# A change to a kernel

A Trainium2 kernel in Tile. Each change is traced through the code before it is run; then its result is given, and at the end why.

## The kernel

This version passes the check below. Parts that the changes do not touch are left out, as marked.

~~~python
import math
from contextlib import ExitStack
import concourse.bass as bass
import concourse.tile as tile
from concourse import mybir
from concourse._compat import with_exitstack
F32 = mybir.dt.float32
I32 = mybir.dt.int32
AF = mybir.ActivationFunctionType
ALU = mybir.AluOpType
AX = mybir.AxisListType
PSUM = bass.MemoryType.PSUM
DRAM = bass.MemoryType.DRAM
# ... lines 14 to 21 stand in the diff
NB = 3
CH = 512
EPS = 1e-5
def _rows(ap, n, width):
    return bass.AP(tensor=ap.tensor, offset=ap.offset, ap=[[0, n], [1, width]])
@with_exitstack
def gnn_mix_moe_kernel(ctx: ExitStack, tc: tile.TileContext, a: dict, out: bass.AP):
    nc = tc.nc
    N = a["x"].shape[0]
    T = a["src_t"].shape[1]
# ... lines 32 to 38 stand in the diff
        return min(CH, N - c * CH)
# ... lines 40 to 94 stand in the diff
            nc.scalar.dma_start(t_, src)
            return t_
        w_g1 = load("w_g1", [P, 2, 2 * MUL], a["W_g1"].rearrange("(k p) f -> p k f", p=P))
        w_g2 = load("w_g2", [P, 2, 2 * MUL], a["W_g2"].rearrange("(k p) f -> p k f", p=P))
        b_g1 = load("b_g1", [P, 2], a["b_g1"])
        b_g2 = load("b_g2", [P, 2], a["b_g2"])
# ... lines 101 to 105 left out
        b_nd0 = load("b_nd0", [P, MUL], _rows(a["b_nd0"], P, MUL))
        w_s1 = load("w_s1", [P, 2, HID], a["W_s1"][0 : 2 * MUL, :].rearrange("(k p) f -> p k f", p=P))
        w_v = load("w_v", [P, 4, D], a["W_v"].rearrange("(k p) f -> p k f", p=P))
        w_out = load("w_out", [P, 4, D], a["W_out"].rearrange("(k p) f -> p k f", p=P))
        b_add = load("b_add", [P, D], _rows(a["b_out"], P, D))
# ... lines 111 to 119 left out
        for s, name in enumerate(("W_qT", "W_kT")):
            wt = load(name, [P, 4, D], a[name].rearrange("(k p) f -> p k f", p=P), work, "wide")
            wr = w.tile([P, 4, NH * FD], F32, name=f"w_r{s}")
            for k2 in range(2):
                ps = psum.tile([P, 2, NH * FD], F32, name="ps_r", tag="mm")
                for kk in range(2):
                    kb = 2 * k2 + kk
                    for hp in range(4):
                        nc.tensor.matmul(
                            ps[:, kk, hp * 2 * FD : (hp + 1) * 2 * FD],
                            wt[:, hp, kb * P : (kb + 1) * P], r2, start=True, stop=True,
                        )
                nc.vector.tensor_copy(wr[:, 2 * k2 : 2 * k2 + 2, :], ps)
# ... lines 133 to 167 stand in the diff
            cols = slice(c * CH, c * CH + m)
            sq = work.tile([P, 3, CH], F32, name="sq", tag="wide")
# ... lines 170 to 176 stand in the diff
            hT = work.tile([P, 2, CH], F32, name="hT", tag="pair")
            for f in range(2):
                ps = psum.tile([P, CH], F32, name="ps_g1", tag="mm")
                nc.tensor.matmul(ps[:, :m], w_g1[:, 0, f * P : (f + 1) * P], xT[:, 0, cols], start=True, stop=False)
                nc.tensor.matmul(ps[:, :m], w_g1[:, 1, f * P : (f + 1) * P], n1[:, cols], start=False, stop=True)
                with tc.issue_after(rooted.ins):
                    nc.scalar.activation(hT[:, f, :m], ps[:, :m], AF.Silu, bias=b_g1[:, f : f + 1])
            xg = work.tile([P, 4, CH], F32, name="xg", tag="wide")
            for f in range(2):
                ps = psum.tile([P, CH], F32, name="ps_g2", tag="mm")
                for k in range(2):
                    nc.tensor.matmul(
                        ps[:, :m], w_g2[:, k, f * P : (f + 1) * P], hT[:, k, :m], start=(k == 0), stop=(k == 1)
                    )
                if f == 0:
                    nc.vector.tensor_scalar(xg[:, 0, :m], ps[:, :m], b_g2[:, 0:1], None, op0=ALU.add)
# ... lines 193 to 197 left out
            ps = psum.tile([P, CH], F32, name="ps_p0", tag="mm")
# ... lines 199 to 201 left out
            for t in tiles_of(c):
# ... lines 203 to 205 left out
                ps = psum.tile([P, HID + 3 * MUL], F32, name="ps_p1", tag="mm")
                nc.tensor.matmul(ps[:n, :HID], p0[:, lo : lo + n], w_s1p, start=True, stop=True)
                for b in range(3):
                    nc.tensor.matmul(
                        ps[:n, HID + b * P : HID + (b + 1) * P], xT[:, 1 + b, t * P : t * P + n], w_pre1,
                        start=True, stop=True,
                    )
                nc.scalar.copy(r[:n, : HID + 3 * MUL], ps[:n])
                ps = psum.tile([P, D], F32, name="ps_nd", tag="mm")
                for b in range(4):
                    nc.tensor.matmul(
                        ps[:n, b * P : (b + 1) * P], xg[:, b, lo : lo + n], w_nd0 if b == 0 else w_nd1,
                        start=True, stop=True,
                    )
                x0 = HID + 3 * MUL
                nc.vector.tensor_add(r[:n, x0 : x0 + MUL], ps[:n, :MUL], b_nd0[:n])
                nc.scalar.copy(r[:n, x0 + MUL :], ps[:n, MUL:])
# ... lines 223 to 229 stand in the diff
            mapped = nc.scalar.activation(e, e, AF.Exp)
            nc.vector.scalar_tensor_tensor(dst, ps, 0.0, e, op0=ALU.max, op1=ALU.add)
            return mapped
        GH = 4
        KVW = GH * HD + GH
        ps_kv = [psum_z.tile([P, GH * HD + 1], F32, name=f"ps_kv{g}") for g in range(2)]
        for t in range(NT):
            n = tn(t)
            rows = slice(t * P, t * P + n)
            ps_k = psum.tile([P, NH * FD], F32, name="ps_k", tag="mm")
            for k in range(4):
                nc.tensor.matmul(ps_k[:n], xT[:, k, rows], w_rk[:, k, :], start=(k == 0), stop=(k == 3))
            ps_v = psum.tile([P, D], F32, name="ps_v", tag="mm")
            for k in range(4):
                nc.tensor.matmul(ps_v[:n], xT[:, k, rows], w_v[:, k, :], start=(k == 0), stop=(k == 3))
# ... lines 245 to 262 left out
        for c in range(NCH):
            m = cn(c)
            cols = slice(c * CH, c * CH + m)
            qf = work.tile([P, 2, CH], F32, name="qf", tag="pair")
            for g in range(2):
                ps = psum.tile([P, CH], F32, name="ps_q", tag="mm")
                for k in range(4):
                    nc.tensor.matmul(
                        ps[:, :m], w_rq[:, k, g * P : (g + 1) * P], xT[:, k, cols], start=(k == 0), stop=(k == 3)
                    )
                mapped = feature_map(qf[:, g, :m], ps[:, :m], P, m)
            for t in tiles_of(c):
                n = tn(t)
                lo = t * P - c * CH
                ps = psum_z.tile([P, 2, 512], F32, name="ps_z")
                for g in range(2):
                    nc.tensor.matmul(ps[:n, g, :KVW], qf[:, g, lo : lo + n], kv[:, g, :], start=True, stop=True)
                rn = work.tile([P, 2, GH, 1], F32, name="rn")
                nc.vector.tensor_scalar(rn[:n, :, :, 0], ps[:n, :, GH * HD : KVW], 1e-6, None, op0=ALU.add)
                nc.vector.reciprocal(rn[:n], rn[:n])
                z = work.tile([P, 2, GH, HD], F32, name="z", tag="one")
                nc.vector.tensor_mul(
# ... lines 285 to 290 stand in the diff
                    nc.tensor.transpose(pt[:, b, :n], zf[:n, b * P : (b + 1) * P], ident[:n, :n])
                zT = work.tile([P, 4, P], F32, name="zT")
                nc.scalar.copy(zT[:, :, :n], pt[:, :, :n])
# ... lines 294 to 426 stand in the diff
        w_o0 = w.tile([P, MUL], F32, name="w_o0")
        nc.scalar.dma_start(w_o0, a["W_o0"])
        w_o1 = w.tile([P, MUL], F32, name="w_o1")
        nc.scalar.dma_start(w_o1, a["W_o1"])
        last = [(c + 2) * P - 1 for c in range(3)]
        w_gate = w.tile([P, 3, NE], F32, name="w_gate")
        for c in range(3):
            nc.scalar.dma_start(w_gate[:, c, :], _rows(a["Wg"][last[c] : last[c] + 1, :], P, NE))
        b_gate = w.tile([P, NE], F32, name="b_gate")
        nc.scalar.dma_start(b_gate, _rows(a["bg"], P, NE))
        b_h = w.tile([P, NE * NL * 4], F32, name="b_h")
# ... lines 438 to 463 stand in the diff
        xs = dram.tile([N, D], F32, name="xs")
        mv = w.tile([P, NT, 2], F32, name="mv3")
        nc.vector.memset(mv, 1.0)
        rs = w.tile([P, NT], F32, name="rs3")
        f3 = w.tile([P, NT, 3], F32, name="f3")
# ... lines 469 to 481 stand in the diff
                for b in range(4):
# ... lines 483 to 489 stand in the diff
            nc.scalar.activation(rs, mv[:, :, 1], AF.Sqrt, bias=eps)
            nc.vector.reciprocal(rs, rs)
            for c in range(3):
                nc.vector.tensor_sub(f3[:, :, c], base[:, :, last[c]], mv[:, :, 0])
                nc.vector.tensor_mul(f3[:, :, c], f3[:, :, c], rs)
            def over_e(v):
                return v.unsqueeze(2).to_broadcast([P, NT, NE])
            def over_t(v):
                return v.unsqueeze(1).to_broadcast([P, NT, NE])
# ... lines 499 to 505 left out
            def first_largest(g, k):
                top = w.tile([P, NT], F32, name=f"top{k}")
                nc.vector.tensor_reduce(top, g, AX.X, ALU.max)
                hot = w.tile([P, NT, NE], F32, name=f"hot{k}")
                nc.vector.tensor_tensor(hot, g, over_e(top), op=ALU.is_equal)
                nc.vector.tensor_mul(hot, hot, over_t(order))
                at = w.tile([P, NT], F32, name=f"at{k}")
# ... lines 513 to 526 left out
            ps_c = psum.tile([P, NT, NE], F32, name="ps_c", tag="mm")
            nc.tensor.matmul(ps_c, after, both, start=True, stop=True)
            ps_n = psum.tile([P, NT, NE], F32, name="ps_n", tag="mm")
# ... lines 530 to 538 left out
            held = w.tile([P, NE, NT], F32, name="held")
            nc.vector.tensor_copy(held, ps_n.rearrange("p t e -> p e t"))
            upto = w.tile([P, NE, NT], F32, name="upto")
# ... lines 542 to 548 left out
            tiles = w.tile([P, NE], F32, name="tiles")
            nc.vector.tensor_reduce(tiles, more, AX.X, ALU.add)
            first = w.tile([P, NE], F32, name="first")
# ... lines 552 to 559 left out
            slot = w.tile([P, 2, NT], F32, name="slot")
# ... lines 561 to 563 left out
            slot_i = w.tile([P, 2, NT], I32, name="slot_i")
            nc.vector.tensor_copy(slot_i, slot)
            at_i = w.tile([P, 2, NT], I32, name="at_i")
# ... lines 567 to 571 left out
            begun = w.tile([P, NS, NE], F32, name="begun")
# ... lines 573 to 581 left out
            same = w.tile([P, NS], F32, name="same")
# ... lines 583 to 595 left out
            for k in range(2):
                for t0 in range(0, NT, 5):
                    ts = slice(t0, t0 + 5)
# ... lines 599 to 618 left out
            share = w.tile([P, NS], F32, name="share")
            nc.vector.tensor_copy(share, ps_i[:, 1, :])
            of = w.tile([P, NS], F32, name="of")
            nc.vector.tensor_scalar(of, ps_i[:, 0, :], -1.0, 0.0, op0=ALU.add, op1=ALU.max)
            in_at = w.tile([P, NS], I32, name="in_at")
            nc.vector.tensor_copy(in_at, of)
            none = w.tile([P, NS], F32, name="none")
            nc.vector.tensor_scalar(none, ps_i[:, 0, :], 0.0, float(2 * NT * P), op0=ALU.is_equal, op1=ALU.mult)
            nc.vector.tensor_add(none, none, of)
            out_at = w.tile([P, NS], I32, name="out_at")
            nc.vector.tensor_copy(out_at, none)
# ... lines 630 to 636 stand in the diff
            nc.vector.tensor_mul(part, hot2, over_e(pr[:, 1, :]))
            nc.vector.tensor_add(mask, mask, part)
            for t in range(NT):
                n = tn(t)
                pm = psum.tile([NE, P], F32, name="ps_m", tag="mm")
                nc.tensor.matmul(pm[:, :n], mask[:n, t, :], ident[:n, :n], start=True, stop=True)
                mT = work.tile([NE, P], F32, name="mT")
                nc.scalar.copy(mT[:, :n], pm[:, :n])
                pb = psum.tile([P, D], F32, name="ps_b", tag="mm")
                nc.tensor.matmul(pb[:n], mT[:, :n], b_o, start=True, stop=True)
                nc.vector.tensor_add(base[:n, t, :], base[:n, t, :], pb[:n])
                nc.scalar.dma_start(out[t * P : t * P + n, :], base[:n, t, :])
        hp = c3.enter_context(tc.tile_pool(name="hp", bufs=3))
        def gather(dst, src, at, j, bound):
            nc.gpsimd.indirect_dma_start(
                out=dst, out_offset=None, in_=src,
                in_offset=bass.IndirectOffsetOnAxis(ap=at[:, j : j + 1], axis=0),
# ... lines 654 to 663 left out
        def transposed(xg):
            ps = psum_y.tile([P, 4, P], F32, name="ps_x", tag="x")
# ... lines 666 to 676 left out
        for j in range(NS):
# ... lines 678 to 683 left out
            bias = hp.tile([P, NL * 4], F32, name="bias")
# ... lines 685 to 688 left out
            for l in range(NL):
                pss = [psum.tile([P, P], F32, name=f"ps_f{f}", tag="mm") for f in range(4)]
# ... lines 691 to 695 left out
                h2 = hp.tile([P, 4, P], F32, name="h")
# ... lines 697 to 730 left out
def _lay_out(inputs):
# ... lines 732 to 736 left out
    E = i["src"].shape[0]
    T = -(-E // (P * G)) * G
# ... lines 739 to 751 left out
        "src_t": by_tile(i["src"]),
        "dst_t": by_tile(i["dst"]),
        "src_row": padded(i["src"]),
        "sh_t": by_tile(i["edge_attr_4"]),
# ... lines 756 to 793 left out
~~~

## The check

Each version is built for the chip and then run in the instruction-level simulator with its race detector on. The run must end, and the outputs must be finite and agree with the reference within bounds. A version can fail by a data race, a semaphore race, a deadlock, NaN or inf, wrong values, a read of memory that it has not written, or a refusal by the build. The simulator fills memory that was never written with NaN and refuses most reads of bytes that still belong to an earlier tile. Tile gives a tile its slot at its first write; tiles of one tag take their slots in the order in which the code first writes them, while other ready work may be reordered; a deadlock over slots is found when the kernel is built.

## Change 1, to the kernel above

~~~diff
--- before.py
+++ after.py
@@ -14,8 +14,10 @@
 P = 128
 D = 512
 MUL = 128
+PR = 2
 G = 4
-NACC = 2
+REC = 40
+CT = 28
 HID = 32
 NH, HD, FD = 8, 64, 32
 NE, NL = 8, 3
@@ -32,7 +34,8 @@
     NT = (N + P - 1) // P
     NCH = (N + CH - 1) // CH
     NS = (2 * N - NE) // P + NE
-    NPAD = (N + P + P - 1) // P * P
+    NPR = (T * P - NT) // (PR * P) + NT
+    NQ = (NPR * PR + G - 1) // G
     def tn(t):
         return min(P, N - t * P)
     def cn(c):
@@ -40,55 +43,170 @@
     def tiles_of(c):
         return range(c * CH // P, c * CH // P + (cn(c) + P - 1) // P)
     const = ctx.enter_context(tc.tile_pool(name="const", bufs=1))
-    keep = ctx.enter_context(tc.tile_pool(name="keep", bufs=1))
     dram = ctx.enter_context(tc.tile_pool(name="dram", bufs=1, space=DRAM))
-    base = keep.tile([P, NT, D], F32, name="base")
-    nc.vector.memset(base[:, NT - 1, :], 0.0)
-    for t in range(NT):
-        nc.sync.dma_start(base[: tn(t), t, :], a["x"][t * P : t * P + tn(t), :])
     jp = const.tile([P, P], I32, name="jp")
     nc.gpsimd.iota(jp, pattern=[[1, P]], base=0, channel_multiplier=-1)
     ident = const.tile([P, P], F32, name="ident")
     nc.vector.tensor_scalar(ident, jp, 0.0, None, op0=ALU.is_equal)
-    before = const.tile([P, P], F32, name="before")
-    nc.vector.tensor_scalar(before, jp, 0.0, None, op0=ALU.is_lt)
+    after = const.tile([P, P], F32, name="after")
+    nc.vector.tensor_scalar(after, jp, 0.0, None, op0=ALU.is_gt)
+    ones = const.tile([P, P], F32, name="ones")
+    nc.vector.memset(ones, 1.0)
     eps = const.tile([P, 1], F32, name="eps")
     nc.vector.memset(eps, EPS)
     half = const.tile([P, 1], F32, name="half")
     nc.vector.memset(half, 0.5)
+    pair_tile = const.tile([P, NPR], I32, name="pair_tile")
     rows_d = dram.tile([N, HID + 3 * MUL], F32, name="rows_d")
     rows_s = dram.tile([N, 3 * MUL + D], F32, name="rows_s")
-    acc = [dram.tile([NPAD, D], F32, name=f"acc{k}") for k in range(NACC)]
+    recs = dram.tile([NQ * G * P, REC], F32, name="recs")
     w_rows = [dram.tile([NE * P, 4 * D], F32, name=f"w_rows{l}") for l in range(NL + 1)]
-    def layer_norm_stats(pool):
-        mv = pool.tile([P, NT, 2], F32, name="mv")
-        nc.vector.memset(mv, 1.0)
-        for t in range(NT):
-            n = tn(t)
-            st = pool.tile([P, 6], F32, name="bn", bufs=3)
-            nc.vector.bn_stats(st[:n], base[:n, t, :])
-            nc.vector.bn_aggr(mv[:n, t, :], st[:n])
-        rs = pool.tile([P, NT], F32, name="rs")
-        nc.scalar.activation(rs, mv[:, :, 1], AF.Sqrt, bias=eps)
-        nc.vector.reciprocal(rs, rs)
-        return mv, rs
-    def normalise(dst, t, mv, rs):
-        n = tn(t)
+    def counted(pool, name, pattern, shape, base=0, channel=0):
+        i_ = pool.tile(shape, I32, name=f"{name}_i")
+        nc.gpsimd.iota(i_, pattern=pattern, base=base, channel_multiplier=channel)
+        f_ = pool.tile(shape, F32, name=name)
+        nc.vector.tensor_copy(f_, i_)
+        return f_
+    def waits_for(ins, other):
+        tc.add_manual_dep(
+            ins.ins, other.ins.name,
+            mybir.DependencyInfo(mybir.DependencyClass.Sync, mybir.DependencyReason.DATA),
+            reason="rows at places known on the chip alone",
+        )
+    lane = counted(const, "lane", [[1, P]], [P, P])
+    with ExitStack() as c1:
+        srt = c1.enter_context(tc.tile_pool(name="srt", bufs=1))
+        chk = c1.enter_context(tc.tile_pool(name="chk", bufs=2))
+        w = c1.enter_context(tc.tile_pool(name="w1", bufs=1))
+        psum = c1.enter_context(tc.tile_pool(name="psum1", bufs=4, space=PSUM))
+        c0 = c1.enter_context(ExitStack())
+        psum_h = c0.enter_context(tc.tile_pool(name="psum_h", bufs=2, space=PSUM))
+        tmp = c0.enter_context(tc.tile_pool(name="tmp", bufs=1))
+        to_i = srt.tile([P, T], I32, name="to_i")
+        nc.sync.dma_start(to_i, a["src_t"])
+        of_i = srt.tile([P, T], I32, name="of_i")
+        nc.sync.dma_start(of_i, a["dst_t"])
+        w_f1 = srt.tile([P, HID], F32, name="w_f1")
+        for r in range(4):
+            nc.sync.dma_start(w_f1[r * HID : (r + 1) * HID, :], a["W_f1"])
+        sh = srt.tile([P, T, 4], F32, name="sh")
+        nc.sync.dma_start(sh, a["sh_t"])
+        zw = NQ * G * REC // 10
+        zero = tmp.tile([P, zw], F32, name="zero")
+        nc.vector.memset(zero, 0.0)
+        flat = recs.rearrange("s f -> (s f)")
+        cleared = [
+            nc.gpsimd.dma_start(
+                flat[k * P * zw : (k + 1) * P * zw].rearrange("(p f) -> p f", p=P), zero
+            )
+            for k in range(10)
+        ]
+        in_tile_i = tmp.tile([P, T], I32, name="in_tile_i")
+        nc.vector.tensor_single_scalar(in_tile_i, to_i, 7, op=ALU.arith_shift_right)
+        in_tile = tmp.tile([P, T], F32, name="in_tile")
+        nc.vector.tensor_copy(in_tile, in_tile_i)
+        to_f = tmp.tile([P, T], F32, name="to_f")
+        nc.vector.tensor_copy(to_f, to_i)
+        local = srt.tile([P, T], F32, name="local")
+        nc.vector.scalar_tensor_tensor(local, in_tile, -float(P), to_f, op0=ALU.mult, op1=ALU.add)
+        one_t = tmp.tile([P, T], F32, name="one_t")
+        nc.vector.memset(one_t, 1.0)
+        hot = tmp.tile([P, NT, T], F32, name="hot")
+        upto = tmp.tile([P, NT, T], F32, name="upto")
+        for b in range(NT):
+            nc.vector.tensor_scalar(hot[:, b, :], in_tile, float(b), None, op0=ALU.is_equal)
+            nc.vector.tensor_tensor_scan(
+                upto[:, b, :], one_t, hot[:, b, :], 0.0, op0=ALU.mult, op1=ALU.add
+            )
+        sums = tmp.tile([P, NT], F32, name="sums")
+        nc.vector.tensor_copy(sums, upto[:, :, T - 1])
+        ps_c = psum.tile([P, NT], F32, name="ps_c", tag="mm")
+        nc.tensor.matmul(ps_c, after, sums, start=True, stop=True)
+        ps_n = psum.tile([P, NT], F32, name="ps_n", tag="mm")
+        nc.tensor.matmul(ps_n, ones, sums, start=True, stop=True)
+        many_i = tmp.tile([P, NT], I32, name="many_i")
+        nc.vector.tensor_scalar(many_i, ps_n, float(PR * P - 1), None, op0=ALU.add)
+        nc.vector.tensor_single_scalar(many_i, many_i, 8, op=ALU.arith_shift_right)
+        many = tmp.tile([P, NT], F32, name="many")
+        nc.vector.tensor_copy(many, many_i)
+        first = srt.tile([P, NT], F32, name="first")
+        nc.vector.tensor_tensor_scan(first, one_t[:, :NT], many, 0.0, op0=ALU.mult, op1=ALU.add)
+        nc.vector.tensor_sub(first, first, many)
+        from_ = tmp.tile([P, NT], F32, name="from_")
+        nc.vector.scalar_tensor_tensor(from_, first, float(PR * P), ps_c, op0=ALU.mult, op1=ALU.add)
+        nc.vector.tensor_single_scalar(from_, from_, -1.0, op=ALU.add)
+        for b in range(NT):
+            nc.vector.scalar_tensor_tensor(
+                upto[:, b, :], upto[:, b, :], from_[:, b : b + 1], hot[:, b, :], op0=ALU.add, op1=ALU.mult
+            )
+        slot = tmp.tile([P, T], F32, name="slot")
+        nc.vector.tensor_reduce(slot, upto.rearrange("p b t -> p t b"), AX.X, ALU.add)
+        slot_i = tmp.tile([P, T], I32, name="slot_i")
+        nc.vector.tensor_copy(slot_i, slot)
+        at_i = srt.tile([P, T], I32, name="at_i")
         nc.vector.tensor_scalar(
-            dst[:n], base[:n, t, :], mv[:n, t, 0:1], rs[:n, t : t + 1],
-            op0=ALU.subtract, op1=ALU.mult,
+            at_i, slot_i, P - 1, 2, op0=ALU.bitwise_and, op1=ALU.logical_shift_left
         )
-    def transpose_rows(dst, src, t, psum):
-        n = tn(t)
-        ps = psum.tile([P, 4, P], F32, name="ps_t", tag="mm")
-        for b in range(4):
-            nc.tensor.transpose(ps[:, b, :n], src[:n, b * P : (b + 1) * P], ident[:n, :n])
-        nc.scalar.copy(dst[:, :, t * P : t * P + n], ps[:, :, :n])
-    with ExitStack() as c1:
-        w = c1.enter_context(tc.tile_pool(name="w1", bufs=1))
+        which = tmp.tile([P, T], I32, name="which")
+        nc.vector.tensor_scalar(
+            which, slot_i, 7, G - 1, op0=ALU.arith_shift_right, op1=ALU.bitwise_and
+        )
+        nc.vector.tensor_tensor(at_i, at_i, which, op=ALU.bitwise_or)
+        nc.vector.tensor_single_scalar(which, slot_i, -G * P, op=ALU.bitwise_and)
+        nc.vector.tensor_tensor(at_i, at_i, which, op=ALU.bitwise_or)
+        placed = []
+        fresh = None
+        for c in range(T // CT):
+            ts = slice(c * CT, (c + 1) * CT)
+            ea = chk.tile([P, CT // 4 * P], F32, name="ea")
+            for r in range(4):
+                e0 = (c * CT + r * (CT // 4)) * P
+                nc.sync.dma_start(
+                    ea[r * HID : (r + 1) * HID, :], a["edge_attr"][:, e0 : e0 + CT // 4 * P]
+                )
+            rec = chk.tile([P, CT, REC], F32, name="rec")
+            reci = rec.bitcast(I32)
+            nc.vector.tensor_copy(rec[:, :, 0:4], sh[:, ts, :])
+            nc.vector.tensor_copy(reci[:, :, 4], of_i[:, ts])
+            nc.vector.tensor_copy(reci[:, :, 5], to_i[:, ts])
+            nc.vector.tensor_copy(rec[:, :, 6], local[:, ts])
+            nc.vector.memset(rec[:, :, 7], 0.0)
+            for h in range(2):
+                ps = psum_h.tile([P, 2, 512], F32, name="ps_h1")
+                for i in range(CT // 4):
+                    for r in range(2):
+                        rows = slice((2 * h + r) * HID, (2 * h + r + 1) * HID)
+                        nc.tensor.matmul(
+                            ps[:, r, i * HID : (i + 1) * HID], ea[rows, i * P : (i + 1) * P], w_f1[rows, :],
+                            start=True, stop=True,
+                        )
+                cw = CT // 4 * HID
+                sp = chk.tile([P, 2, cw], F32, name="sp1")
+                nc.scalar.activation(sp, ps[:, :, :cw], AF.Abs)
+                nc.scalar.activation(sp, sp, AF.Exp, scale=-1.0)
+                fresh = nc.scalar.activation(sp, sp, AF.Ln, bias=half, scale=0.5)
+                for r in range(2):
+                    i0 = (2 * h + r) * (CT // 4)
+                    nc.vector.scalar_tensor_tensor(
+                        rec[:, i0 : i0 + CT // 4, 8:], ps[:, r, :cw].rearrange("p (i f) -> p i f", f=HID), 0.0,
+                        sp[:, r, :].rearrange("p (i f) -> p i f", f=HID), op0=ALU.max, op1=ALU.add,
+                    )
+            for i in range(CT):
+                t = c * CT + i
+                put = nc.gpsimd.indirect_dma_start(
+                    out=recs[:, :], out_offset=bass.IndirectOffsetOnAxis(ap=at_i[:, t : t + 1], axis=0),
+                    in_=rec[:, i, :], in_offset=None,
+                )
+                placed.append(put)
+        for put in placed:
+            for z in cleared:
+                waits_for(put, z)
+            tc.declare_no_dep(put.ins, group="put", reason="edges have places of their own")
+            tc.add_to_no_dep_group("put", put.ins)
+        c0.close()
+        lnp = c1.enter_context(tc.tile_pool(name="lnp", bufs=4))
         big = c1.enter_context(tc.tile_pool(name="big1", bufs=1))
         work = c1.enter_context(tc.tile_pool(name="work1", bufs=2))
-        psum = c1.enter_context(tc.tile_pool(name="psum1", bufs=4, space=PSUM))
         psum_z = c1.enter_context(tc.tile_pool(name="psum_z", bufs=1, space=PSUM))
         def load(name, shape, src, pool=w, tag=None):
             t_ = pool.tile(shape, F32, name=name, tag=tag or name)
@@ -133,35 +251,35 @@
             w_r.append(wr)
         w_rq, w_rk = w_r
         xT = big.tile([P, 4, N], F32, name="xT")
-        mv, rs = layer_norm_stats(w)
         for t in range(NT):
             n = tn(t)
+            rows = slice(t * P, t * P + n)
+            x = lnp.tile([P, D], F32, name="x")
+            nc.sync.dma_start(x[:n], a["x"][rows, :])
+            st = lnp.tile([P, 6], F32, name="bn")
+            nc.vector.bn_stats(st[:n], x[:n])
+            mv = lnp.tile([P, 2], F32, name="mv")
+            nc.vector.bn_aggr(mv[:n], st[:n])
+            rs = lnp.tile([P, 1], F32, name="rs")
+            nc.scalar.activation(rs[:n], mv[:n, 1:2], AF.Ln, bias=eps[:n])
+            fresh = nc.scalar.activation(rs[:n], rs[:n], AF.Exp, scale=-0.5)
             xn = work.tile([P, D], F32, name="xn")
-            normalise(xn, t, mv, rs)
-            added = nc.gpsimd.tensor_add(base[:n, t, :], base[:n, t, :], b_add[:n])
-            nc.vector.tensor_add(base[:n, t, :], base[:n, t, :], xn[:n])
-            transpose_rows(xT, xn, t, psum)
-        zero = w.tile([P, 2 * D], F32, name="zero")
-        nc.gpsimd.memset(zero, 0.0)
-        with tc.issue_after(added.ins):
-            for k in range(NACC):
-                r0 = N if k == 0 else 0
-                while r0 < NPAD:
-                    left = NPAD - r0
-                    n, r = (min(2 * P, left), 2) if left % 2 == 0 else (1, 1)
-                    nc.gpsimd.dma_start(
-                        acc[k][r0 : r0 + n, :].rearrange("(p r) d -> p (r d)", r=r),
-                        zero[: n // r, : r * D],
-                    )
-                    r0 += n
-        with tc.issue_after(added.ins):
-            for e in range(NE):
-                for l in range(NL + 1):
-                    src = a["Wh"][e, l] if l < NL else a["Wo"][e]
-                    nc.gpsimd.dma_start(
-                        w_rows[l][e * P : (e + 1) * P, :].rearrange("p (k f) -> p k f", k=4),
-                        src.rearrange("(k p) f -> p k f", p=P),
-                    )
+            nc.vector.tensor_scalar(
+                xn[:n], x[:n], mv[:n, 0:1], rs[:n], op0=ALU.subtract, op1=ALU.mult
+            )
+            nc.vector.tensor_add(x[:n], x[:n], xn[:n])
+            nc.sync.dma_start(out[rows, :], x[:n])
+            ps = psum.tile([P, 4, P], F32, name="ps_t", tag="mm")
+            for b in range(4):
+                nc.tensor.transpose(ps[:, b, :n], xn[:n, b * P : (b + 1) * P], ident[:n, :n])
+            nc.scalar.copy(xT[:, :, rows], ps[:, :, :n])
+        for e in range(NE):
+            for l in range(NL + 1):
+                src = a["Wh"][e, l] if l < NL else a["Wo"][e]
+                nc.sync.dma_start(
+                    w_rows[l][e * P : (e + 1) * P, :].rearrange("p (k f) -> p k f", k=4),
+                    src.rearrange("(k p) f -> p k f", p=P),
+                )
         n1 = big.tile([P, N], F32, name="n1")
         for c in range(NCH):
             m = cn(c)
@@ -170,7 +288,8 @@
             nc.vector.tensor_mul(sq[:, :, :m], xT[:, 1:4, cols], xT[:, 1:4, cols])
             nc.vector.tensor_add(sq[:, 0, :m], sq[:, 0, :m], sq[:, 1, :m])
             nc.vector.tensor_add(sq[:, 0, :m], sq[:, 0, :m], sq[:, 2, :m])
-            rooted = nc.scalar.activation(n1[:, cols], sq[:, 0, :m], AF.Sqrt, scale=1.0 / 3.0)
+            with tc.issue_after(fresh.ins):
+                rooted = nc.scalar.activation(n1[:, cols], sq[:, 0, :m], AF.Sqrt, scale=1.0 / 3.0)
         for c in range(NCH):
             m = cn(c)
             cols = slice(c * CH, c * CH + m)
@@ -223,7 +342,18 @@
                 rows = slice(t * P, t * P + n)
                 nc.sync.dma_start(rows_d[rows, :], r[:n, : HID + 3 * MUL])
                 nc.sync.dma_start(rows_s[rows, :], r[:n, HID:])
-                nc.sync.dma_start(acc[0][rows, :], r[:n, x0:])
+        pair_no = counted(srt, "pair_no", [[1, NPR]], [P, NPR])
+        pair_f = srt.tile([P, NPR], F32, name="pair_f")
+        for k0 in range(0, NPR, 44):
+            ks = slice(k0, min(NPR, k0 + 44))
+            k = ks.stop - k0
+            begun = srt.tile([P, 44, NT], F32, name="begun")
+            nc.vector.tensor_tensor(
+                begun[:, :k, :], pair_no[:, ks].unsqueeze(2).to_broadcast([P, k, NT]),
+                first.unsqueeze(1).to_broadcast([P, k, NT]), op=ALU.is_ge,
+            )
+            nc.vector.tensor_reduce(pair_f[:, ks], begun[:, :k, :], AX.X, ALU.add)
+        nc.vector.tensor_scalar(pair_tile, pair_f, -1.0, None, op0=ALU.add)
         def feature_map(dst, ps, n, m):
             e = work.tile([P, CH], F32, name="fm")[:n, :m]
             nc.vector.tensor_scalar(e, ps, 0.0, None, op0=ALU.min)
@@ -285,6 +415,10 @@
                     z[:n], ps[:n, :, : GH * HD].rearrange("p g (h f) -> p g h f", h=GH),
                     rn[:n].to_broadcast([n, 2, GH, HD]),
                 )
+                rows = slice(t * P, t * P + n)
+                y = lnp.tile([P, D], F32, name="y", bufs=2)
+                nc.sync.dma_start(y[:n], out[rows, :])
+                nc.vector.tensor_add(y[:n], y[:n], b_add[:n])
                 pt = psum.tile([P, 4, P], F32, name="ps_zt", tag="mm")
                 zf = z.rearrange("p g h f -> p (g h f)")
                 for b in range(4):
@@ -294,133 +428,217 @@
                 po = psum.tile([P, D], F32, name="ps_o", tag="mm")
                 for k in range(4):
                     nc.tensor.matmul(po[:n], zT[:, k, :n], w_out[:, k, :], start=(k == 0), stop=(k == 3))
-                nc.vector.tensor_add(base[:n, t, :], base[:n, t, :], po[:n])
+                nc.vector.tensor_add(y[:n], y[:n], po[:n])
+                nc.sync.dma_start(out[rows, :], y[:n])
+    keep = ctx.enter_context(tc.tile_pool(name="keep", bufs=1))
+    acc = keep.tile([P, NT, D], F32, name="acc")
     with ExitStack() as c2:
         w = c2.enter_context(tc.tile_pool(name="w2", bufs=1))
-        gat = c2.enter_context(tc.tile_pool(name="gat", bufs=3))
+        gat = c2.enter_context(tc.tile_pool(name="gat", bufs=4))
         work = c2.enter_context(tc.tile_pool(name="work2", bufs=2))
-        ps1 = c2.enter_context(tc.tile_pool(name="ps1", bufs=1, space=PSUM))
-        ps2 = c2.enter_context(tc.tile_pool(name="ps2", bufs=2, space=PSUM))
-        to_i = w.tile([P, T], I32, name="to_i")
-        nc.sync.dma_start(to_i, a["src_t"])
-        of_i = w.tile([P, T], I32, name="of_i")
-        nc.sync.dma_start(of_i, a["dst_t"])
-        sh = w.tile([P, T, 4], F32, name="sh")
-        nc.sync.dma_start(sh, a["sh_t"])
-        w_f1 = w.tile([HID, HID], F32, name="w_f1")
-        nc.scalar.dma_start(w_f1, a["W_f1"])
+        ps_a = c2.enter_context(tc.tile_pool(name="ps_a", bufs=1, space=PSUM))
+        ps_w = c2.enter_context(tc.tile_pool(name="ps_w", bufs=1, space=PSUM))
+        ps_o = c2.enter_context(tc.tile_pool(name="ps_o", bufs=2, space=PSUM))
         w_s1c = w.tile([P, HID], F32, name="w_s1c")
         nc.scalar.dma_start(w_s1c, a["W_s1"][2 * MUL :, :])
-        w_fs = w.tile([2 * HID, D], F32, name="w_fs")
-        nc.scalar.dma_start(w_fs[:HID], a["W_f2"])
-        nc.scalar.dma_start(w_fs[HID:], a["W_s2"])
-        to_f = w.tile([P, T], F32, name="to_f")
-        nc.vector.tensor_copy(to_f, to_i)
-        spare_i = w.tile([P, 1], I32, name="spare_i")
-        nc.gpsimd.iota(spare_i, pattern=[[0, 1]], base=N, channel_multiplier=1)
-        spare = w.tile([P, 1], F32, name="spare")
-        nc.vector.tensor_copy(spare, spare_i)
-        away = w.tile([P, T], F32, name="away")
-        nc.vector.tensor_scalar(away, to_f, spare, -1.0, op0=ALU.subtract, op1=ALU.mult)
+        nc.vector.tensor_single_scalar(w_s1c, w_s1c, 1.0 / 3.0, op=ALU.mult)
+        w_f2 = w.tile([P, D], F32, name="w_f2")
+        w_s2 = w.tile([P, D], F32, name="w_s2")
+        for r in range(4):
+            nc.scalar.dma_start(w_f2[r * HID : (r + 1) * HID, :], a["W_f2"])
+            nc.scalar.dma_start(w_s2[r * HID : (r + 1) * HID, :], a["W_s2"])
+        nc.vector.tensor_single_scalar(w_f2[:, 3 * MUL :], w_f2[:, 3 * MUL :], 1.0 / math.sqrt(3.0), op=ALU.mult)
+        nc.vector.memset(acc, 0.0)
         with tc.issue_after(mapped.ins):
             table = nc.scalar.preload_act_table_set("natural_log_exp_and_others")
-        isq3 = 1.0 / math.sqrt(3.0)
-        for g in range(T // G):
-            gs = slice(g * G, (g + 1) * G)
-            gd = gat.tile([P, G, HID + 3 * MUL], F32, name="gd")
-            gx = gat.tile([P, G, 3 * MUL + D], F32, name="gx")
-            for i in range(G):
-                t = g * G + i
+        class Quad:
+            pass
+        quads = [Quad() for _ in range(NQ)]
+        def fetch(q, k):
+            Q = quads[q]
+            if k == 0:
+                Q.rec = gat.tile([P, G, REC], F32, name="rec2", bufs=6)
+                loaded = nc.sync.dma_start(
+                    Q.rec, recs[q * G * P : (q + 1) * G * P, :].rearrange("(p i) f -> p i f", i=G)
+                )
+                if q == 0:
+                    for put in placed:
+                        waits_for(loaded, put)
+                Q.gd = gat.tile([P, G, HID + 3 * MUL], F32, name="gd", bufs=3)
+                Q.gx = gat.tile([P, G, 3 * MUL + D], F32, name="gx", bufs=5)
+            reci = Q.rec.bitcast(I32)
+            for i in (2 * k, 2 * k + 1):
                 nc.gpsimd.indirect_dma_start(
-                    out=gd[:, i, :], out_offset=None, in_=rows_d[:, :],
-                    in_offset=bass.IndirectOffsetOnAxis(ap=to_i[:, t : t + 1], axis=0),
+                    out=Q.gd[:, (i + 2) % G, :], out_offset=None, in_=rows_d[:, :],
+                    in_offset=bass.IndirectOffsetOnAxis(ap=reci[:, i, 5:6], axis=0),
                 )
                 nc.gpsimd.indirect_dma_start(
-                    out=gx[:, i, :], out_offset=None, in_=rows_s[:, :],
-                    in_offset=bass.IndirectOffsetOnAxis(ap=of_i[:, t : t + 1], axis=0),
-                )
-            row = gat.tile([P, G, P], I32, name="row")
-            nc.sync.dma_start(row.rearrange("p g j -> p (g j)"), _rows(a["src_row"][g * G * P :], P, G * P))
-            ea = gat.tile([HID, G * P], F32, name="ea")
-            nc.sync.dma_start(ea, a["edge_attr"][:, g * G * P : (g + 1) * G * P])
-            sel = work.tile([P, G, P], F32, name="sel")
-            nc.vector.tensor_tensor(
-                sel, row, to_f[:, gs].unsqueeze(2).to_broadcast([P, G, P]), op=ALU.is_equal
-            )
-            dup = work.tile([P, G, P], F32, name="dup")
-            nc.vector.tensor_mul(dup, sel, before.unsqueeze(1).to_broadcast([P, G, P]))
-            cnt = work.tile([P, G], F32, name="cnt")
-            nc.vector.tensor_reduce(cnt, dup, AX.X, ALU.add)
-            nc.vector.scalar_tensor_tensor(cnt, cnt, 0.0, away[:, gs], op0=ALU.is_gt, op1=ALU.mult)
-            at = work.tile([P, G], I32, name="at", bufs=3)
-            nc.vector.tensor_add(at, cnt, to_f[:, gs])
-            prod = work.tile([P, G, 3 * MUL], F32, name="prod")
-            nc.vector.tensor_mul(prod, gd[:, :, HID:], gx[:, :, : 3 * MUL])
-            ps_ip = ps1.tile([P, G * P], F32, name="ps_ip")
+                    out=Q.gx[:, i, :], out_offset=None, in_=rows_s[:, :],
+                    in_offset=bass.IndirectOffsetOnAxis(ap=reci[:, i, 4:5], axis=0),
+                )
+        def products(q):
+            Q = quads[q]
+            Q.prod = work.tile([P, G, 3 * MUL], F32, name="prod")
+            for k in range(2):
+                g = slice(2 * k, 2 * k + 2)
+                nc.gpsimd.tensor_mul(
+                    Q.prod[:, g, :], Q.gd[:, g, HID:], Q.gx[:, 2 - 2 * k : 4 - 2 * k, : 3 * MUL]
+                )
+        def turn(q):
+            Q = quads[q]
+            ps = ps_a.tile([P, G, P], F32, name="ps_ip")
             for i in range(G):
                 for b in range(3):
                     nc.tensor.matmul(
-                        ps_ip[:, i * P : (i + 1) * P], prod[:, i, b * P : (b + 1) * P], ident,
+                        ps[:, i, :], Q.prod[:, i, b * P : (b + 1) * P], ident, is_transpose=True,
                         start=(b == 0), stop=(b == 2),
                     )
-            ip = work.tile([P, G * P], F32, name="ip")
-            nc.scalar.activation(ip, ps_ip, AF.Copy, scale=1.0 / 3.0)
-            ps_h = ps1.tile([2 * HID, G * P], F32, name="ps_h")
-            nc.tensor.matmul(ps_h[:HID], w_f1, ea, start=True, stop=True)
+            Q.ip = work.tile([P, G, P], F32, name="ip")
+            nc.scalar.copy(Q.ip, ps)
+        def hidden(q):
+            Q = quads[q]
+            Q.ps = ps_a.tile([P, 3, P], F32, name="ps_h")
+            ps = Q.ps[:, 2, :].rearrange("p (i f) -> p i f", f=HID)
             for i in range(G):
-                es = slice(i * P, (i + 1) * P)
-                nc.tensor.matmul(ps_h[HID:, es], gd[:, i, :HID], ident, start=True, stop=False)
-                nc.tensor.matmul(ps_h[HID:, es], w_s1c, ip[:, es], start=False, stop=True)
-            sp = work.tile([2 * HID, G * P], F32, name="sp")
-            nc.scalar.activation(sp, ps_h, AF.Abs)
+                nc.tensor.matmul(ps[:, i, :], Q.ip[:, i, :], w_s1c, start=True, stop=True)
+            Q.h1 = work.tile([P, G, HID], F32, name="h1")
+            nc.vector.tensor_copy(Q.h1, Q.rec[:, :, 8:])
+            Q.h = work.tile([P, G, HID], F32, name="h2")
+            nc.vector.tensor_add(Q.h, ps, Q.gd[:, :, :HID])
+        def softplus(q):
+            Q = quads[q]
+            sp = work.tile([P, G, HID], F32, name="sp")
+            nc.scalar.activation(sp, Q.h, AF.Abs)
             with tc.issue_after(table.ins):
                 nc.scalar.activation(sp, sp, AF.Exp, scale=-1.0)
-            nc.scalar.activation(sp, sp, AF.Ln, bias=half[: 2 * HID], scale=0.5)
-            hid = work.tile([2 * HID, G * P], F32, name="hid")
-            nc.vector.scalar_tensor_tensor(hid, ps_h, 0.0, sp, op0=ALU.max, op1=ALU.add)
-            for i in range(G):
-                t = g * G + i
-                es = slice(i * P, (i + 1) * P)
-                wa = ps2.tile([P, D], F32, name="wa")
-                nc.tensor.matmul(wa, hid[:HID, es], w_fs[:HID], start=True, stop=True)
-                wb = ps2.tile([P, D], F32, name="wb")
-                nc.tensor.matmul(wb, hid[HID:, es], w_fs[HID:], start=True, stop=True)
-                wt = work.tile([P, D], F32, name="wt")
-                nc.scalar.activation(wt[:, : 2 * MUL], wa[:, : 2 * MUL], AF.Copy, scale=sh[:, t, 0:1])
-                nc.scalar.copy(wt[:, 2 * MUL :], wa[:, 2 * MUL :])
-                nc.vector.tensor_mul(wt, wt, wb)
-                w1, w3, w2, w4 = (wt[:, k * MUL : (k + 1) * MUL] for k in range(4))
-                x0, xa, xb, xc = (gx[:, i, (3 + k) * MUL : (4 + k) * MUL] for k in range(4))
-                dot = work.tile([P, MUL], F32, name="dot")
-                nc.scalar.activation(dot, xa, AF.Copy, scale=sh[:, t, 1:2])
-                nc.vector.scalar_tensor_tensor(dot, xb, sh[:, t, 2:3], dot, op0=ALU.mult, op1=ALU.add)
-                nc.vector.scalar_tensor_tensor(dot, xc, sh[:, t, 3:4], dot, op0=ALU.mult, op1=ALU.add)
-                nc.vector.scalar_tensor_tensor(dot, dot, isq3, w4, op0=ALU.mult, op1=ALU.mult)
-                ft = work.tile([P, 4, MUL], F32, name="ft")
-                nc.vector.tensor_mul(ft[:, 0, :], w1, x0)
-                nc.vector.tensor_add(ft[:, 0, :], ft[:, 0, :], dot)
-                nc.vector.tensor_mul(w2, w2, x0)
-                nc.vector.tensor_mul(
-                    ft[:, 1:4, :], gx[:, i, 4 * MUL :].rearrange("p (b u) -> p b u", b=3),
-                    w3.unsqueeze(1).to_broadcast([P, 3, MUL]),
-                )
-                for b in range(1, 4):
+            nc.scalar.activation(sp, sp, AF.Ln, bias=half, scale=0.5)
+            nc.vector.scalar_tensor_tensor(Q.h, Q.h, 0.0, sp, op0=ALU.max, op1=ALU.add)
+        def turn_hidden(q):
+            Q = quads[q]
+            nc.tensor.transpose(Q.ps[:, 0, :], Q.h1.rearrange("p i f -> p (i f)"), ident)
+            nc.tensor.transpose(Q.ps[:, 1, :], Q.h.rearrange("p i f -> p (i f)"), ident)
+            Q.hT = work.tile([P, 2, P], F32, name="hT")
+            nc.scalar.copy(Q.hT, Q.ps[:, :2, :])
+        pairs = [Quad() for _ in range(NPR)]
+        def parts(s):
+            return quads[s // 2], (s % 2 * 2, s % 2 * 2 + 1)
+        def weigh(s):
+            Q, tiles = parts(s)
+            R = pairs[s]
+            wa = ps_w.tile([P, PR, D], F32, name="wa")
+            wb = ps_w.tile([P, PR, D], F32, name="wb")
+            for k, i in enumerate(tiles):
+                r = slice(i * HID, (i + 1) * HID)
+                nc.tensor.matmul(wa[:, k, :], Q.hT[r, 0, :], w_f2[r, :], start=True, stop=True)
+            for k, i in enumerate(tiles):
+                i = (i + 2) % G
+                r = slice(i * HID, (i + 1) * HID)
+                nc.tensor.matmul(wb[:, k, :], Q.hT[r, 1, :], w_s2[r, :], start=True, stop=True)
+            R.wt = work.tile([P, PR, D], F32, name="wt")
+            for k, i in enumerate(tiles):
+                nc.scalar.activation(
+                    R.wt[:, k, : 2 * MUL], wa[:, k, : 2 * MUL], AF.Copy, scale=Q.rec[:, i, 0:1]
+                )
+            nc.scalar.copy(R.wt[:, :, 2 * MUL :], wa[:, :, 2 * MUL :])
+            nc.vector.tensor_mul(R.wt, R.wt, wb)
+        def dots(s):
+            Q, tiles = parts(s)
+            R = pairs[s]
+            R.dot = work.tile([P, PR, MUL], F32, name="dot")
+            x = Q.gx[:, :, 3 * MUL :]
+            for k, i in enumerate(tiles):
+                nc.scalar.activation(R.dot[:, k, :], x[:, i, MUL : 2 * MUL], AF.Copy, scale=Q.rec[:, i, 1:2])
+        def dots2(s):
+            Q, tiles = parts(s)
+            R = pairs[s]
+            x = Q.gx[:, :, 3 * MUL :]
+            for c in (2, 3):
+                for k, i in enumerate(tiles):
                     nc.vector.scalar_tensor_tensor(
-                        ft[:, b, :], w2, sh[:, t, b : b + 1], ft[:, b, :], op0=ALU.mult, op1=ALU.add
-                    )
-                ps_s = ps2.tile([P, D], F32, name="ps_s")
-                nc.tensor.matmul(ps_s, sel[:, i, :], ft.rearrange("p b u -> p (b u)"), start=True, stop=True)
-                so = work.tile([P, D], F32, name="so", bufs=6)
-                nc.scalar.copy(so, ps_s)
-                nc.gpsimd.indirect_dma_start(
-                    out=acc[i % NACC][:, :], out_offset=bass.IndirectOffsetOnAxis(ap=at[:, i : i + 1], axis=0),
-                    in_=so, in_offset=None, compute_op=ALU.add,
-                )
+                        R.dot[:, k, :], x[:, i, c * MUL : (c + 1) * MUL], Q.rec[:, i, c : c + 1], R.dot[:, k, :],
+                        op0=ALU.mult, op1=ALU.add,
+                    )
+        def which(s):
+            Q, tiles = parts(s)
+            R = pairs[s]
+            R.one = work.tile([P, PR, P], F32, name="one")
+            nc.vector.tensor_tensor(
+                R.one, lane.unsqueeze(1).to_broadcast([P, PR, P]),
+                Q.rec[:, tiles[0] : tiles[1] + 1, 6:7].to_broadcast([P, PR, P]), op=ALU.is_equal,
+            )
+        def feats(s):
+            Q, tiles = parts(s)
+            R = pairs[s]
+            ts = slice(tiles[0], tiles[1] + 1)
+            R.ft = work.tile([P, PR, 2, D], F32, name="ft")
+            R.au = work.tile([P, PR, MUL], F32, name="au")
+            x = Q.gx[:, ts, 3 * MUL :]
+            w1, w3, w2, w4 = (R.wt[:, :, k * MUL : (k + 1) * MUL] for k in range(4))
+            nc.vector.tensor_mul(R.au, w2, x[:, :, :MUL])
+            for k, i in enumerate(tiles):
+                for c in range(1, 4):
+                    nc.scalar.activation(
+                        R.ft[:, k, 1, c * MUL : (c + 1) * MUL], R.au[:, k, :], AF.Copy, scale=Q.rec[:, i, c : c + 1]
+                    )
+            nc.vector.tensor_mul(R.ft[:, :, 0, :MUL], w1, x[:, :, :MUL])
+            nc.vector.tensor_mul(
+                R.ft[:, :, 0, MUL:].rearrange("p k (b u) -> p k b u", b=3),
+                x[:, :, MUL:].rearrange("p k (b u) -> p k b u", b=3),
+                w3.unsqueeze(2).to_broadcast([P, PR, 3, MUL]),
+            )
+            nc.vector.tensor_mul(R.ft[:, :, 1, :MUL], w4, R.dot)
+        def gather_up(s):
+            R = pairs[s]
+            ps = ps_o.tile([P, D], F32, name="ps_s")
+            for k in range(PR):
+                for m in range(2):
+                    nc.tensor.matmul(
+                        ps, R.one[:, k, :], R.ft[:, k, m, :], start=(k == 0 and m == 0), stop=(k == 1 and m == 1)
+                    )
+            b = nc.vector.value_load(pair_tile[0:1, s : s + 1], min_val=0, max_val=NT - 1)
+            sums = acc[:, bass.ds(b, 1), :].rearrange("p t f -> p (t f)")
+            nc.vector.tensor_add(sums, sums, ps)
+        with tc.manual_schedule(
+            engines={mybir.EngineType.PE, mybir.EngineType.Activation, mybir.EngineType.DVE, mybir.EngineType.Pool}
+        ):
+            LEAD = 9
+            for s in range(-LEAD, NPR):
+                def at(k, ahead):
+                    q, r = divmod(s + ahead, 2)
+                    return q if r == k and 0 <= q < NQ and s + ahead >= 0 else None
+                f = s + LEAD
+                if 0 <= f < NPR:
+                    fetch(f // 2, f % 2)
+                q = at(1, 6)
+                if q is not None:
+                    products(q)
+                if 0 <= s + 1 < NPR:
+                    dots(s + 1)
+                    which(s + 1)
+                    weigh(s + 1)
+                q = at(1, 5)
+                if q is not None:
+                    turn(q)
+                q = at(0, 4)
+                if q is not None:
+                    hidden(q)
+                q = at(1, 3)
+                if q is not None:
+                    softplus(q)
+                if 0 <= s + 1 < NPR:
+                    dots2(s + 1)
+                    feats(s + 1)
+                q = at(0, 2)
+                if q is not None:
+                    turn_hidden(q)
+                if s >= 0:
+                    gather_up(s)
     with ExitStack() as c3:
         wts = c3.enter_context(tc.tile_pool(name="wts", bufs=1))
         w = c3.enter_context(tc.tile_pool(name="w3", bufs=1))
         psum = c3.enter_context(tc.tile_pool(name="psum3", bufs=6, space=PSUM))
         psum_y = c3.enter_context(tc.tile_pool(name="psum_y", bufs=1, space=PSUM))
+        base = acc
         w_set = [
             [wts.tile([P, 4, D], F32, name=f"we{b}_{l}") for l in range(NL + 1)] for b in range(NB)
         ]
@@ -438,26 +656,15 @@
         nc.scalar.dma_start(b_h, a["bh"])
         b_o = w.tile([NE, D], F32, name="b_o")
         nc.scalar.dma_start(b_o, a["bo"])
-        def counted(name, pattern, shape, base=0, channel=0):
-            i_ = w.tile(shape, I32, name=f"{name}_i")
-            nc.gpsimd.iota(i_, pattern=pattern, base=base, channel_multiplier=channel)
-            f_ = w.tile(shape, F32, name=name)
-            nc.vector.tensor_copy(f_, i_)
-            return f_
-        after = w.tile([P, P], F32, name="after")
-        nc.vector.tensor_scalar(after, jp, 0.0, None, op0=ALU.is_gt)
-        ones = w.tile([P, P], F32, name="ones")
-        nc.vector.memset(ones, 1.0)
-        tok = counted("tok", [[P, NT]], [P, NT], channel=1)
+        tok = counted(w, "tok", [[P, NT]], [P, NT], channel=1)
         valid = w.tile([P, NT], F32, name="valid")
         nc.vector.tensor_scalar(valid, tok, float(N), None, op0=ALU.is_lt)
         tok1 = w.tile([P, NT], F32, name="tok1")
         nc.vector.scalar_tensor_tensor(tok1, tok, 1.0, valid, op0=ALU.add, op1=ALU.mult)
-        order = counted("order", [[-1, NE]], [P, NE], base=NE)
-        each = counted("each", [[1, NS]], [P, NS])
-        lane = counted("lane", [[1, P]], [P, P])
-        row = counted("row", [[0, 1]], [P, 1], channel=1)
-        fills = counted("fills", [[0, NE], [P, NT]], [P, NE, NT])
+        order = counted(w, "order", [[-1, NE]], [P, NE], base=NE)
+        each = counted(w, "each", [[1, NS]], [P, NS])
+        row = counted(w, "row", [[0, 1]], [P, 1], channel=1)
+        fills = counted(w, "fills", [[0, NE], [P, NT]], [P, NE, NT])
         firsts = w.tile([P, NE, NT], F32, name="firsts")
         nc.vector.memset(firsts, 1.0)
         nc.vector.memset(firsts[:, :, 0:1], 0.0)
@@ -469,13 +676,16 @@
         with tc.tile_pool(name="work3", bufs=2) as work:
             for t in range(NT):
                 n = tn(t)
-                ac = work.tile([P, NACC, D], F32, name="ac", bufs=3)
-                for k in range(NACC):
-                    nc.sync.dma_start(ac[:n, k, :], acc[k][t * P : t * P + n, :])
-                nc.vector.tensor_add(ac[:n, 0, :], ac[:n, 0, :], ac[:n, 1, :])
+                own = work.tile([P, 2, D], F32, name="own", bufs=2)
+                nc.sync.dma_start(own[:n, 0, :], rows_s[t * P : t * P + n, 3 * MUL :])
+                nc.sync.dma_start(own[:n, 1, :], out[t * P : t * P + n, :])
                 pt = psum.tile([P, 4, P], F32, name="ps_at", tag="mm")
                 for b in range(4):
-                    nc.tensor.transpose(pt[:, b, :n], ac[:n, 0, b * P : (b + 1) * P], ident[:n, :n])
+                    fs = slice(b * P, (b + 1) * P)
+                    for k, src in enumerate((acc[:n, t, fs], own[:n, 0, fs])):
+                        nc.tensor.matmul(
+                            pt[:, b, :n], src, ident[:n, :n], is_transpose=True, start=(k == 0), stop=(k == 1)
+                        )
                 oT = work.tile([P, 4, P], F32, name="oT")
                 nc.scalar.copy(oT[:, :, :n], pt[:, :, :n])
                 po = psum.tile([P, D], F32, name="ps_lo", tag="mm")
@@ -483,7 +693,7 @@
                     nc.tensor.matmul(
                         po[:n, b * P : (b + 1) * P], oT[:, b, :n], w_o0 if b == 0 else w_o1, start=True, stop=True
                     )
-                nc.vector.tensor_add(base[:n, t, :], base[:n, t, :], po[:n])
+                nc.vector.tensor_add(base[:n, t, :], own[:n, 1, :], po[:n])
                 st = work.tile([P, 6], F32, name="bn3", bufs=3)
                 nc.vector.bn_stats(st[:n], base[:n, t, :])
                 nc.vector.bn_aggr(mv[:n, t, :], st[:n])
@@ -630,7 +840,9 @@
             for t in range(NT):
                 n = tn(t)
                 xn = work.tile([P, D], F32, name="xn3", bufs=3)
-                normalise(xn, t, mv, rs)
+                nc.vector.tensor_scalar(
+                    xn[:n], base[:n, t, :], mv[:n, t, 0:1], rs[:n, t : t + 1], op0=ALU.subtract, op1=ALU.mult
+                )
                 nc.sync.dma_start(xs[t * P : t * P + n, :], xn[:n])
             mask = w.tile([P, NT, NE], F32, name="mask")
             nc.vector.tensor_mul(mask, hot1, over_e(pr[:, 0, :]))
~~~

### Trace

1. The hunks in order.
 - Header: PR=2, REC=40 and CT=28 arrive, NACC goes. NPAD gives way to NPR and NQ.
 - Front: `base`, `before` and the norm helpers go. `after`, `ones`, `lane`, `pair_tile` and DRAM `recs` come. A sort phase uses pools srt, chk, tmp and PSUM psum1 (4), psum_h (2 tiles of 2 banks).
 - Layer norm goes per tile, with x plus xn stored to `out`. Weight rows move to the sync queue.
 - `n1` is issued after `fresh`. The store to acc[0] goes. `pair_f` and `pair_tile` are built.
 - Attention reads `out` into `y` and writes it back.
 - The edge phase becomes a pipeline under `tc.manual_schedule`, with PSUM pools ps_a (1), ps_w (1), ps_o (2) and SBUF `acc`.
 - Third phase: `base = acc`, shared constants, `own` in place of `ac`, transposes that accumulate, and an inlined normalise.

2. PSUM in the sort phase. psum1 has one tag "mm" with 4 slots of one bank. psum_h has 2 slots of [P,2,512] F32, which is 2 banks each. The total is 8. After `c0.close()`, psum_z holds ps_kv0, ps_kv1 and the 2 banks of ps_z: 4+4=8, which fits.

3. Row tiles in `ps_h1`: can two of them meet in one bank? `rows = slice((2 * h + r) * HID, ...)` starts at 0 or 32 for h=0 and at 64 or 96 for h=1. The output is `ps[:, r, ...]`, so each row tile has its own bank within a tile, and h=0 and h=1 use different slots. A reused slot waits for its readers. The Trainium skill (PSUM) warns against different row tiles in one bank, and here each has its own.

4. Slot arithmetic. `slot` is 256*first + exclusive count over partitions + running count - 1. Rank 0 of tile 0 gives 0. For slot 130, (130&127)<<2 = 8, (130>>7)&3 = 1 and 130&-512 = 0, so the row is 9. The reader `"(p i) f -> p i f", i=G` puts row 9 at p=2, i=1, which matches. NPR is the bound on the sum of ceil(n/256) over NT tiles. Unfilled rows are zero: zw = 16*NQ, and 10*128*16*NQ equals NQ*512*40, so all of `recs` is cleared. A zero record has sh=0, so all of its features are zero. Divisibility of T by 28 depends on input sizes that are left out.

5. Order on `recs`. Every put waits on every clear, and the first load waits on every put (`if q == 0: for put in placed`). Later loads are on the same sync queue, where queue order alone orders no completion, but load 0 is issued only after its waits are met and `recs` is then complete. Tracking of `recs`, a DRAM tile, also applies. Puts go to distinct rows, so the no-dependency group is harmless.

6. `out` is stored, loaded to `y`, stored again, then loaded to `own`. Whether the builder tracks an argument AP as it does a tile is not shown in the printed lines. It stays open, a possible fault only.

7. Swapped halves. `Q.gd[:, (i + 2) % G, :]` holds tile i at place i+2. `prod` place 0..1 takes gd 0..1 (tiles 2,3) with gx 2..3, and the second half mirrors it. `Q.h` place j is therefore tile (j+2)%4. `weigh` uses `(i + 2) % G` for wb and plain i for wa, since `h1` comes from `rec` unswapped. This agrees. Bases 0/32 and 64/96 write wa and wb, each k in its own bank.

8. Edge-phase PSUM banks: ps_ip is 2048 B and ps_h is 3*128*4 = 1536 B, so ps_a takes 2 banks. wa and wb take 2 each, so 4. ps_s takes 2. The total is 8, with exactly one slot for `ps_h`.

9. Accumulating `is_transpose=True` on F32: the Trainium skill (PSUM) says that a transpose of 1- or 2-byte elements never accumulates, while an fp32 one sets the bits. These operands are 4-byte, so that warning does not name them. Whether the builder and simulator add is not stated.

10. Pipeline times, from `divmod(s + ahead, 2)`, for quad q: fetch at s=2q-9 and 2q-8; products (1,6) at 2q-5; turn (1,5) at 2q-4; hidden (0,4) at 2q-4; softplus (1,3) at 2q-2; turn_hidden (0,2) at 2q-2; weigh of its pairs at 2q-1 and 2q.

11. SBUF rotations. gd has 3 slots: q+3 is first written at 2q-3, after hidden(q) at 2q-4. gx has 5: q+5 is first written at 2q+1, after feats(2q+1) at 2q. rec2 has 6: q+6 is loaded at 2q+3, after its last reader at 2q. prod: q+2 at 2q-1, after turn(q) at 2q-4. ft and one: `gather_up(s)` in trip s precedes the writes for s+2 in trip s+1. All of these close.

12. PSUM `ps_ip`, one slot: turn(q) writes it and `nc.scalar.copy(Q.ip, ps)` reads it in the same call, so the next turn two trips later finds its readers earlier in every order. This closes too.

13. PSUM `ps_h`, one slot. `Q.ps = ps_a.tile([P, 3, P], F32, name="ps_h")` is first written in hidden(q) at 2q-4 by the matmuls into `Q.ps[:, 2, :]`. It is still used in turn_hidden(q) at 2q-2: `nc.tensor.transpose(Q.ps[:, 0, :], ...)`, another transpose into `[:, 1, :]`, then `nc.scalar.copy(Q.hT, Q.ps[:, :2, :])`. Is hidden(q+1) after that? It falls at 2(q+1)-4 = 2q-2, the same trip. Within a trip the body calls `hidden(q)` before `softplus(q)` and `turn_hidden(q)`.

14. First trips by hand. s=-4: at(0,4) gives q=0, so hidden(0) takes the slot; at(0,2) is None because s+2 is negative. s=-3: neither is due. s=-2: at(0,4) gives q=1, so hidden(1) comes first; at(1,3) gives softplus(0); at(0,2) gives turn_hidden(0). Hidden(1)'s first matmul needs the slot of quad 0's ps_h. Its release depends on all accessors, among them the two transposes and the copy of turn_hidden(0).

15. Could PE run turn_hidden(0) first? Those transposes are PE instructions behind hidden(1)'s matmul in the code. `tc.manual_schedule(engines={...PE...})` names PE as an engine whose order is the written one. PE thus waits at hidden(1) for a release that needs PE instructions behind it. No other engine can break this, since softplus(0) only supplies Q.h. Every even trip repeats the pattern, for instance s=10 with hidden(7) ahead of turn_hidden(6).

16. Remaining places. `acc` is memset in full, so the later reads `base[:, :, last[c]]` find written bytes in the last tile. `pair_tile` is written in full by the -1.0 add before `value_load`. `lane` and `after` are in `const` and live into the third phase. Per partition, the gather pool is about 95 KiB and work2 51 KiB; the full sum needs N, which is left out.

17. Weighing. The slot cycle of steps 13 to 15 arises from printed lines at s=-2 and holds for every data set, provided that manual scheduling keeps PE's written order. It is found while the kernel is built. Steps 6 and 9 are only possible faults. The forecast is a deadlock over the single `ps_h` slot.

Verdict before the run: it deadlocks (chance of passing: 10 in 100).

### Result

The version deadlocked.

~~~text
DeadlockException: Deadlock detected!
Tile rec2_5190 (needed by I-5191, InstDMACopy from kernel.py::461) is waiting for a slot of tag 'rec2' (without tag= or offset=, a tile's tag is its name) of pool 'gat' (bufs=6); all of that tag's slots are held by rec2_4714, rec2_4742, rec2_4770, rec2_4825, rec2_4889, rec2_5032.
Tile ps_h_4871 (needed by I-4872, InstMatmult from kernel.py::503) is waiting for a slot of tag 'ps_h' (without tag= or offset=, a tile's tag is its name) of pool 'ps_a' (bufs=1); all of that tag's slots are held by ps_h_4816.
Tile gd_4891 (needed by I-4895, InstDMACopy from kernel.py::471) is waiting for a slot of tag 'gd' (without tag= or offset=, a tile's tag is its name) of pool 'gat' (bufs=3); all of that tag's slots are held by gd_4744, gd_4772, gd_4827.
If the tiles on a line above must be live at the same time, raise bufs= for their tag or give some of them another tag.
  line 1002, in kernel: with tile.TileContext(nc) as tc:
~~~

## Trying a fix

Steps 13 to 15 found it: `ps_h_4871`, the tile of `hidden(1)`, waits for the one `ps_a` slot that `ps_h_4816` of quad 0 holds until `turn_hidden(0)`. The `gd` and `rec2` waits follow from it. The repair must put `turn_hidden(q)` before `hidden(q + 1)`; all eight PSUM banks are taken.

~~~diff
--- before.py
+++ after.py
@@ -620,7 +620,4 @@
                 if q is not None:
                     turn(q)
-                q = at(0, 4)
-                if q is not None:
-                    hidden(q)
                 q = at(1, 3)
                 if q is not None:
@@ -632,4 +629,7 @@
                 if q is not None:
                     turn_hidden(q)
+                q = at(0, 4)
+                if q is not None:
+                    hidden(q)
                 if s >= 0:
                     gather_up(s)
~~~

Quad 0's transposes and copy now precede the first matmul of `hidden(1)`, so the slot comes free in written order. `turn` still precedes `hidden` in the trip, and `softplus` reads the new `Q.h` two trips later. No buffer is added. The risks are later faults that the deadlock hid: an odd NPR would leave half of the last quad unfetched, and the fp32 accumulating transpose and the dependencies through `out` are untested. Chance of passing: 77 in 100.

The patched version passed the check.

The run confirms that calling `hidden` after `turn_hidden` removes the cycle: the patch cures the fault for the check, though the patched version was not run on a chip. It gives up the early place of `hidden` in the trip. "The repair must put" is false: `ps_o` with one slot and `ps_h` with two also fill eight banks and let `hidden(q+2)` follow `turn_hidden(q)`. The run does not settle an odd NPR.

## Why change 1 failed

With one slot in the tag `ps_h`, the next quad's first write needs every access to the old tile ahead of it. The rule comes from `bufs=1`, and the written PE order of `tc.manual_schedule` turns it into a cycle here. Before the change, each group wrote and last read its `ps_h` within one loop body, with no later group's write between and no `tc.manual_schedule`.

On a chip. The build stops while the instructions are being ordered, so no program exists and nothing reaches a chip.

The trace in hindsight. Steps 13 to 15 decided it, and they hold. Step 15 rested on a guess that `tc.manual_schedule` keeps PE's written order; the deadlock, and the pass after a change of call order alone, support it.

Outside the verdict, a number of step 16 is false: "the gather pool is about 95 KiB". rec2 6*640, gd 3*6656 and gx 5*14336 make 95488 bytes, 93.25 KiB.

The doubts of steps 6 and 9 are not settled by the deadlock. The lines of both remain in the patched version, and its pass shows no fault in the simulator from either.

To carry over. In a hand-ordered software pipeline, for each tag compare the trip and the place within the trip of a tile's last use with the first write of the tile `bufs` later. With one slot and both in the same trip, calling the last use first avoids this cycle. The other order deadlocks where that use, or something it needs, stands behind the write on an engine whose order is kept.
